# A change to a kernel

A Trainium2 kernel in raw Bass. Each change is traced through the code before it is run; then its result is given, and at the end why.

## The inputs

From the reference program:

~~~python
kernel_name = 'mk_adj_resnorm_d4_adj_r2_2f43be'
~~~

The reference program's inputs, by name, type and shape:

~~~text
x: float32 [128, 128, 384]
adj: bool [128, 128, 128]
L0_gnn_Wq: float32 [384, 384]
L0_gnn_bq: float32 [384]
L0_gnn_Wk: float32 [384, 384]
L0_gnn_bk: float32 [384]
L0_gnn_Wv: float32 [384, 384]
L0_gnn_bv: float32 [384]
L0_gnn_Wf: float32 [384, 384]
L0_gnn_bf: float32 [384]
L1_gnn_W: float32 [12, 384, 32]
L1_gnn_b: float32 [32]
L1_gnn_w_src: float32 [12, 32, 1]
L1_gnn_w_dst: float32 [12, 32, 1]
L1_gnn_H_w: float32 [384, 384]
L1_gnn_H_b: float32 [384]
L2_gnn_Wq: float32 [384, 384]
L2_gnn_bq: float32 [384]
L2_gnn_Wk: float32 [384, 384]
L2_gnn_bk: float32 [384]
L2_gnn_Wv: float32 [384, 384]
L2_gnn_bv: float32 [384]
L2_gnn_Wf: float32 [384, 384]
L2_gnn_bf: float32 [384]
L3_gnn_W: float32 [12, 384, 32]
L3_gnn_b: float32 [32]
L3_gnn_w_src: float32 [12, 32, 1]
L3_gnn_w_dst: float32 [12, 32, 1]
L3_gnn_H_w: float32 [384, 384]
L3_gnn_H_b: float32 [384]
~~~

## The kernel

This version passes the check below. Parts that the changes do not touch are left out, as marked.

~~~python
import concourse.bass as bass
from concourse import mybir
# ... lines 3 to 8 stand in the diff
    sd = np.zeros((128, 2, 3, 96), np.float32)
    for g in range(3):
        for a in range(12):
            sel[32 * g + a, 0, a, :] = 1.0
# ... lines 13 to 21 stand in the diff
    GH, DG = 12, 32
    NEG = -9000000000000000.0 * 8.0
    EPS = 1e-5
    U = 2 * N
    ctx = ExitStack()
    with ctx:
        def sb(name, shape, dt=f32):
            return ctx.enter_context(nc.sbuf_tensor(name, shape, dt))
        def sem(name):
            return ctx.enter_context(nc.semaphore(name))
        def sems(name, n):
            return [sem(f"{name}{i}") for i in range(n)]
# ... lines 34 to 71 stand in the diff
        thT = sb("thT", [128, KT, 128])
        sd = sb("sd", [96, 128], bf16)
# ... lines 74 to 110 stand in the diff
            return not isinstance(u, int) or u >= 0
        def dmas(u, par):
            return 8 * u + 16 - 8 * par
        def run(eng, period):
            def half(v):
                return None if v < 0 or v >= U else v // N
            for lo, hi, loop in ((0, 4, 0), (4, N, 1), (N, N + 2, 0), (N + 2, U, 1), (U, U + 2, 0)):
                if loop and hi > lo:
                    with eng.Fori(lo, hi - 1, 2) as u:
                        for par in range(2):
                            period(u + par if par else u, par, lo // N, lo // N, lo // N)
                else:
                    for u in range(lo, hi):
                        period(u, u % 2, half(u), half(u - 1), half(u - 2))
# ... lines 125 to 145 stand in the diff
                    if have(v - 2):
                        sp.wait_ge(g_xb, v - 1)
                        sp.wait_ge(p_xT, v - 1)
                    if ld == 1:
                        sp.wait_ge(s_st[par], dmas(v - N, par))
                    sp.dma_start(x[:, par, :], I["x"][v, :, :] if ld == 0 else mid[v - N, :, :]).then_inc(s_x[par], 16)
                    sp.wait_ge(s_const, 16 * 3)
                    if have(v - 2):
                        sp.wait_ge(a_nota, v - 1)
                    sp.dma_start(adj[:, par, :], I["adj"][v - ld * N, :, :]).then_inc(s_adj[par], 16)
                if stv is not None:
                    sp.wait_ge(s_const, 16 * 3)
                    sp.wait_ge(d_res, v - 3)
                    sp.dma_start(mid[v - 4, :, :] if stv == 0 else out[v - 4 - N, :, :], res[:, par, :]).then_inc(s_st[par], 16)
            def half(v):
                return None if v < 0 or v >= U else v // N
            for lo, hi, loop in ((0, 4, 0), (4, N, 1), (N, N + 4, 0), (N + 4, U, 1), (U, U + 4, 0)):
                if loop and hi > lo:
                    with sp.Fori(lo, hi - 1, 2) as v:
                        for par in range(2):
                            step(v + par if par else v, par, lo // N, lo // N)
                else:
                    for v in range(lo, hi):
                        step(v, v % 2, half(v), half(v - 4))
            for par in range(2):
                sp.wait_ge(s_st[par], dmas(U - 2 + par, par))
        @block.tensor
# ... lines 173 to 197 stand in the diff
                        if have(k - 1):
                            pe.wait_ge(a_ptG[t], k)
                        mm(Z[:, t * 512:(t + 1) * 512], sd[:, :], selb[:, 0, 4 * t:4 * t + 4, :],
                           start=True, stop=False)
                        for a in range(4 * t, 4 * t + 4):
                            last = mm(Z3[:, a, :], selb[:, 1, a, :], sd[:, :], start=False, stop=(a == 4 * t + 3))
                        last.then_inc(p_z[t], 1)
                if A is not None:
                    pe.wait_ge(a_xT, u + 1)
                    if have(k - 1):
                        pe.wait_ge(d_o, k)
                    for f in range(KT):
                        for t in range(KT):
                            last = mm(W0[:, f * 128:(f + 1) * 128], Wq[:, A, t, f * 128:(f + 1) * 128], xT[:, t, :],
                                      start=(t == 0), stop=(t == KT - 1))
                    last.then_inc(p_q, 1)
                    if have(j):
                        pe.wait_ge(d_y0, j + 1)
                    for f in range(KT):
                        for t in range(KT):
# ... lines 218 to 230 stand in the diff
                if A is not None:
                    pe.wait_ge(a_nb, u + 1)
                    if have(j):
                        pe.wait_ge(a_ptT, j + 1)
# ... lines 235 to 315 stand in the diff
                    av(nb[:, :], adj[:, par, :], ACT.Copy, scale=-NEG, bias=NEG).then_inc(a_nb, 1)
                if B is not None:
                    for t in range(3):
                        act.wait_ge(p_z[t], k + 1)
# ... lines 320 to 376 stand in the diff
            n_set = [0]
            def chained(ins):
# ... lines 379 to 398 stand in the diff
                dve.wait_ge(p_f, j + 1)
                dve.wait_ge(g_xb, j + 1)
                if have(j - 1):
                    dve.wait_ge(d_y, j)
                v.tensor_tensor(y0[:, :], W1[:, 0:D], xb[:, :], ALU.add).then_inc(d_y0, 1)
                dve.wait_ge(d_y0, j + 1)
                v.bn_stats(st[:, :], y0[:, :]).then_inc(d_st, 1)
                dve.wait_ge(s_setup, 1)
                dve.wait_ge(d_st, j + 1)
                v.bn_aggr(mv[:, :], st[:, :]).then_inc(d_mv, 1)
                dve.wait_ge(d_mv, j + 1)
                v.tensor_scalar(ve[:, :], mv[:, 1:2], EPS, None, ALU.add).then_inc(d_ve, 1)
            def y_norm(j, jp):
                dve.wait_ge(g_rs, j + 1)
                if have(j - 2):
# ... lines 414 to 438 stand in the diff
                        dve.wait_ge(a_nota, k + 1)
                        dve.wait_ge(d_L[t], k + 1)
# ... lines 441 to 488 stand in the diff
                    v.tensor_copy(sd[:, :], W2[0:96, 0:128]).then_inc(d_hi, 1)
                    dve.wait_ge(d_hi, j + 1)
                    v.tensor_tensor(sr[:, :], W2[0:96, 0:128], sd[:, :], ALU.subtract).then_inc(d_r1, 1)
                    dve.wait_ge(d_r1, j + 1)
                    v.tensor_copy(sm[:, :], sr[:, :]).then_inc(d_mid, 1)
                    v.tensor_copy(sd[32:64, :], sr[32:64, :]).then_inc(d_sp1, 1)
# ... lines 495 to 537 stand in the diff
                if F is not None:
                    pool.wait_ge(d_ve, j + 1)
                    g.tensor_tensor(rs[:, :], ve[:, :], mhalf[:, :], ALU.pow).then_inc(g_rs, 1)
                if A is not None:
                    pool.wait_ge(s_x[par], dmas(u, par))
# ... lines 543 to 557 stand in the diff
    from concourse.bass_utils import run_bass_kernel_spmd
    N = NGRAPH
    nc = bacc.Bacc("TRN2", target_bir_lowering=False, num_devices=1)
    arrays = {}
    for name, a in inputs.items():
# ... lines 563 to 565 left out
        if name.endswith(("bq", "bk", "w_src", "w_dst")):
            a = a.reshape(3, 128).T
# ... lines 568 to 571 left out
    mid = nc.dram_tensor("mid", (N, 128, 384), mybir.dt.float32, kind="Internal").ap()
    out = nc.dram_tensor("out", (N, 128, 384), mybir.dt.float32, kind="ExternalOutput").ap()
# ... lines 574 to 576 left out
~~~

## The check

Each version is built for the chip and then run in the instruction-level simulator with its race detector on. The run must end, and the outputs must be finite and agree with the reference within bounds. A version can fail by a data race, a semaphore race, a deadlock, NaN or inf, wrong values, a read of memory that it has not written, or a refusal by the build. The simulator fills memory that was never written with NaN and refuses most reads of bytes that still belong to an earlier tile. The race detector takes semaphore waits and drains, with what follows from them, as order. Queue order serves between TensorE's matmuls and transposes, except in the row-tile case below; on another engine it does not order a compute instruction's write after an earlier compute instruction's read, whatever the distance. It also counts as data races, when nothing orders them, two engines on one PSUM bank and 32-partition quadrant, reads included; two matmuls from different row tiles of one tiling mode into one bank and quadrant; and two Pool instructions in which different Q7 cores both read or both write the same 16 partitions, the cores being counted from each operand's start partition. A wait on an engine's compute instruction covers its earlier compute instructions. Most reads of SBUF or PSUM bytes last written under another tensor's name are refused, padding included.

## Change 1, to the kernel above

~~~diff
--- before.py
+++ after.py
@@ -3,6 +3,7 @@
 from contextlib import ExitStack
 NGRAPH = 128
 def _consts():
+    import ml_dtypes
     import numpy as np
     ident = np.eye(128, dtype=np.float32)
     sel = np.zeros((96, 2, 12, 128), np.float32)
@@ -13,9 +14,9 @@
             sel[32 * g + 12 + a, 1, a, :] = 1.0
             sd[32 * (a % 4):32 * (a % 4) + 32, 0, a // 4, 32 * g + a] = 1.0
             sd[32 * (a % 4):32 * (a % 4) + 32, 1, a // 4, 32 * g + 12 + a] = 1.0
-    return {"c_ident": ident, "c_sel": sel.reshape(96, -1), "c_sd": sd.reshape(128, -1)}
+    return {"c_ident": ident, "c_sel": sel.astype(ml_dtypes.bfloat16), "c_sd": sd.reshape(128, -1)}
 def build(nc, N, I, mid, out):
-    f32, bf16, u8 = mybir.dt.float32, mybir.dt.bfloat16, mybir.dt.uint8
+    f32, f32r, bf16, u8 = mybir.dt.float32, mybir.dt.float32r, mybir.dt.bfloat16, mybir.dt.uint8
     ALU, ACT, AX = mybir.AluOpType, mybir.ActivationFunctionType, mybir.AxisListType
     D, KT = 384, 3
     AH, DH = 6, 64
@@ -34,38 +35,40 @@
         Z = ctx.enter_context(nc.psum_tensor("Z", [128, GH * 128], f32))
         S = ctx.enter_context(nc.psum_tensor("S", [128, 1024], f32))
         W = [ctx.enter_context(nc.psum_tensor(f"W{i}", [128, 512], f32)) for i in range(3)]
-        Wq, Wk, Wv, Wf, Wg, Wh = [sb(n, [128, 2, KT, D]) for n in ("Wq", "Wk", "Wv", "Wf", "Wg", "Wh")]
+        Wq, Wk = [sb(n, [128, 2, KT, D]) for n in ("Wq", "Wk")]
+        Wv, Wf, Wg, Wh = [(sb(n + "h", [128, 2, KT, D], f32r), sb(n + "l", [128, 2, KT, D], f32r))
+                          for n in ("Wv", "Wf", "Wg", "Wh")]
+        stage = sb("stage", [128, 4, KT, D])
         bq, bk = sb("bq", [128, 2, KT]), sb("bk", [128, 2, KT])
         bv, bf, bg, bh = [sb(n, [128, 2, D]) for n in ("bv", "bf", "bg", "bh")]
         wsrc, wdst = sb("wsrc", [128, 2, KT]), sb("wdst", [128, 2, KT])
         Wsd = sb("Wsd", [128, 2, KT, 96])
         sdmask = sb("sdmask", [128, 2, KT, 96])
-        sdtmp = sb("sdtmp", [128, 2, KT, 96])
         ident = sb("ident", [128, 128])
         identb = sb("identb", [128, 128], bf16)
-        self32 = sb("self32", [96, 2 * GH * 128])
         selb = sb("selb", [96, 2, GH, 128], bf16)
         masked = sb("masked", [128, 1])
         mhalf = sb("mhalf", [128, 1])
+        eighth = sb("eighth", [128, AH])
         x = sb("x", [128, 2, D])
         adj = sb("adj", [128, 2, 128], u8)
         nota = sb("nota", [128, 2, 128], u8)
         nb = sb("nb", [128, 128], bf16)
         xb = sb("xb", [128, D])
         xT = sb("xT", [128, KT, 128])
+        xTh, xTl = sb("xTh", [128, KT, 128], f32r), sb("xTl", [128, KT, 128], f32r)
         qT, kT = sb("qT", [128, KT, 128]), sb("kT", [128, KT, 128])
-        va = sb("va", [128, AH, DH + 1])
+        va = sb("va", [128, D])
         mT = sb("mT", [128, AH])
         pT = sb("pT", [128, AH, 128])
         ptT = sb("ptT", [128, AH, 128])
-        rT = sb("rT", [128, AH])
-        cn = sb("cn", [128, D])
-        cT = sb("cT", [128, KT, 128])
+        bT, lT, rT = sb("bT", [128, AH]), sb("lT", [128, AH]), sb("rT", [128, AH])
+        cTh, cTl = sb("cTh", [128, KT, 128], f32r), sb("cTl", [128, KT, 128], f32r)
         y0 = sb("y0", [128, D])
         y = sb("y", [128, 2, D])
         st, mv, ve, rs = sb("st", [128, 6]), sb("mv", [128, 2]), sb("ve", [128, 1]), sb("rs", [128, 1])
-        yT = sb("yT", [128, KT, 128])
-        ha = sb("ha", [128, 2, GH, DG + 1])
+        yTh, yTl = sb("yTh", [128, KT, 128], f32r), sb("yTl", [128, KT, 128], f32r)
+        ha = sb("ha", [128, 2, D])
         th = sb("th", [128, D])
         gb = sb("gb", [128, D])
         gt = sb("gt", [128, 2, D])
@@ -74,37 +77,39 @@
         sr = sb("sr", [96, 128])
         sm = sb("sm", [96, 128], bf16)
         zw = sb("zw", [128, GH, 128])
+        sdtmp = zw[:, 0:6, 0:96].rearrange("p (s t) c -> p s t c", s=2)
         L = sb("L", [128, GH, 128])
         mG = sb("mG", [128, GH])
         ptG = sb("ptG", [128, GH, 128])
-        rG = sb("rG", [128, GH])
-        o, om, oe, oq, od = [sb(n, [128, D]) for n in ("o", "om", "oe", "oq", "od")]
+        lG, rG = sb("lG", [128, GH]), sb("rG", [128, GH])
+        oT = sb("oT", [128, KT, 128])
+        o, om, oe, oq, od, op, os_ = [sb(n, [128, D]) for n in ("o", "om", "oe", "oq", "od", "op", "os")]
         st2, mv2, ve2, rs2 = sb("st2", [128, 6]), sb("mv2", [128, 2]), sb("ve2", [128, 1]), sb("rs2", [128, 1])
         res = sb("res", [128, 2, D])
-        s_const, s_w0, s_w1 = (sem(n) for n in ("s_const", "s_w0", "s_w1"))
+        s_const = sem("s_const")
+        s_w, s_stage = sems("s_w", 2), sems("s_stage", 2)
+        s_split = sems("s_split", 2)
         s_x, s_adj, s_st = sems("s_x", 2), sems("s_adj", 2), sems("s_st", 2)
-        s_w = [s_w0, s_w1]
         s_setup, s_pset = sem("s_setup"), sem("s_pset")
-        p_xT, p_q, p_k, p_v, p_s, p_ptT, p_ctx, p_cT, p_f = (sem("p_" + n) for n in "xT q k v s ptT ctx cT f".split())
-        p_yT, p_h, p_g, p_thT, p_sd, p_av = (sem("p_" + n) for n in "yT h g thT sd av".split())
+        p_xT, p_q, p_k, p_v, p_s, p_ptT, p_ctx, p_f = (sem("p_" + n) for n in "xT q k v s ptT ctx f".split())
+        p_yT, p_h, p_g, p_thT, p_sd, p_av, p_o = (sem("p_" + n) for n in "yT h g thT sd av o".split())
         p_z, p_ptG = sems("p_z", 3), sems("p_ptG", 3)
-        a_xT, a_expT, a_ptT, a_cT, a_yT, a_th, a_gt, a_thT, a_e = (sem("a_" + n) for n in "xT expT ptT cT yT th gt thT e".split())
-        a_nb, a_nota = sem("a_nb"), sem("a_nota")
+        a_xT, a_xTh, a_expT, a_ptT, a_cTh, a_yTh, a_th, a_gt, a_thT, a_oT, a_e = (
+            sem("a_" + n) for n in "xT xTh expT ptT cTh yTh th gt thT oT e".split())
+        a_nb, a_nota, a_q, a_k = sem("a_nb"), sem("a_nota"), sem("a_q"), sem("a_k")
         a_w, a_expG, a_ptG = sems("a_w", 3), sems("a_expG", 3), sems("a_ptG", 3)
-        d_q, d_k, d_v, d_mT, d_subT, d_rT, d_cn = (sem("d_" + n) for n in "q k v mT subT rT cn".split())
+        d_xTl, d_yTl, d_cTl, d_v, d_mT, d_rT = (sem("d_" + n) for n in "xTl yTl cTl v mT rT".split())
         d_y0, d_st, d_mv, d_ve, d_y = (sem("d_" + n) for n in "y0 st mv ve y".split())
         d_h, d_gb, d_hi, d_r1, d_mid, d_sp1, d_sd = (sem("d_" + n) for n in "h gb hi r1 mid sp1 sd".split())
         d_L, d_pred, d_mG = sems("d_L", 3), sems("d_pred", 3), sems("d_mG", 3)
-        d_rG, d_o, d_om, d_oq, d_od, d_ou, d_os, d_st2, d_mv2, d_ve2, d_res = (
-            sem("d_" + n) for n in "rG o om oq od ou os st2 mv2 ve2 res".split())
-        g_xb, g_rs, g_rs2 = (sem("g_" + n) for n in "xb rs rs2".split())
-        g_sub = sems("g_sub", 3)
+        d_rG, d_o, d_om, d_oq, d_od, d_os, d_st2, d_mv2, d_ve2, d_res = (
+            sem("d_" + n) for n in "rG o om oq od os st2 mv2 ve2 res".split())
+        g_xb, g_rs, g_rs2, g_bT, g_op, g_ou = (sem("g_" + n) for n in "xb rs rs2 bT op ou".split())
+        g_pn = sems("g_pn", 2)
         W0, W1, W2 = W
         S4 = S[:, :].rearrange("p (b c) -> p b c", b=2)[:, :, 0:384].rearrange("p b (j k) -> p b j k", j=3)
         Z3 = Z[:, :].rearrange("p (a m) -> p a m", m=128)
         t3 = lambda ap: ap[:, 0:D].rearrange("p (t n) -> p t n", t=KT)
-        ctxP = W1[:, 0:AH * (DH + 1)].rearrange("p (h d) -> p h d", h=AH)
-        avP = W0[:, 0:GH * (DG + 1)].rearrange("p (a e) -> p a e", a=GH)
         slots = lambda ap: ap[:, :, :].rearrange("p (b j) k -> p b j k", b=2)
         bc = lambda ap, n: ap.unsqueeze(len(ap.shape)).to_broadcast(list(ap.shape) + [n])
         def have(u):
@@ -125,21 +130,25 @@
         block = ctx.enter_context(nc.Block())
         @block.sync
         def _(sp):
-            for dst, src in ((ident[:, :], I["c_ident"]), (self32[:, :], I["c_sel"]),
+            for dst, src in ((ident[:, :], I["c_ident"]), (selb[:, :, :, :], I["c_sel"]),
                              (sdmask[:, :, :, :].rearrange("p a t c -> p (a t c)"), I["c_sd"])):
                 sp.dma_start(dst, src).then_inc(s_const, 16)
             for i in range(2):
                 A_, G_ = f"L{2 * i}_gnn_", f"L{2 * i + 1}_gnn_"
-                for t_, n_ in ((Wq, A_ + "Wq"), (Wk, A_ + "Wk"), (Wv, A_ + "Wv"), (Wf, A_ + "Wf"), (Wh, G_ + "H_wT")):
+                for t_, n_ in ((Wq, A_ + "Wq"), (Wk, A_ + "Wk")):
                     sp.dma_start(t_[:, i, :, :], I[n_].rearrange("(t p) n -> p t n", p=128)).then_inc(s_w[i], 16)
-                for t in range(KT):
-                    sp.dma_start(Wg[:, i, t, :].rearrange("p (a e) -> p a e", a=GH),
-                                 I[G_ + "W"][:, t * 128:(t + 1) * 128, :].rearrange("a p e -> p a e")).then_inc(s_w[i], 16)
                 for t_, n_ in ((bv, A_ + "bv"), (bf, A_ + "bf"), (bh, G_ + "H_b")):
                     sp.dma_start(t_[:, i, :], I[n_].partition_broadcast(128)).then_inc(s_w[i], 16)
                 sp.dma_start(bg[:, i, 0:DG], I[G_ + "b"].partition_broadcast(128)).then_inc(s_w[i], 16)
                 for t_, n_ in ((bq, A_ + "bq"), (bk, A_ + "bk"), (wsrc, G_ + "w_src"), (wdst, G_ + "w_dst")):
                     sp.dma_start(t_[:, i, :], I[n_]).then_inc(s_w[i], 16)
+                if i == 1:
+                    sp.wait_ge(s_split[0], 1)
+                for c, n_ in ((0, A_ + "Wv"), (1, A_ + "Wf"), (3, G_ + "H_wT")):
+                    sp.dma_start(stage[:, c, :, :], I[n_].rearrange("(t p) n -> p t n", p=128)).then_inc(s_stage[i], 16)
+                for t in range(KT):
+                    sp.dma_start(stage[:, 2, t, :].rearrange("p (a e) -> p a e", a=GH),
+                                 I[G_ + "W"][:, t * 128:(t + 1) * 128, :].rearrange("a p e -> p a e")).then_inc(s_stage[i], 16)
             def step(v, par, ld, stv):
                 if ld is not None:
                     sp.wait_ge(s_const, 16 * 3)
@@ -173,25 +182,33 @@
         def _(pe):
             mm, tr = nc.tensor.matmul, nc.tensor.transpose
             pe.wait_ge(s_setup, 1)
-            pe.wait_ge(s_w0, 16 * 16)
-            pe.wait_ge(s_w1, 16 * 16)
-            def x_transpose(v, par):
-                pe.wait_ge(s_x[par], dmas(v, par))
-                if have(v - 2):
-                    pe.wait_ge(d_r1, v - 1)
+            pe.wait_ge(s_w[0], 16 * 10)
+            pe.wait_ge(s_split[0], 1)
+            def split3(ps, xh, xl, w, i):
                 for t in range(KT):
-                    last = tr(W2[:, t * 128:(t + 1) * 128], x[:, par, t * 128:(t + 1) * 128], ident[:, :])
-                last.then_inc(p_xT, 1)
+                    mm(ps, xh[:, t, :], w[0][:, i, t, :], start=(t == 0), stop=False)
+                    mm(ps, xh[:, t, :], w[1][:, i, t, :], start=False, stop=False)
+                    last = mm(ps, xl[:, t, :], w[0][:, i, t, :], start=False, stop=(t == KT - 1))
+                return last
             def period(u, par, A, F, B):
                 j, k = u - 1, u - 2
                 jp = 1 - par
                 if A is not None:
-                    x_transpose(u, par)
-                if F is not None:
-                    pe.wait_ge(a_cT, j + 1)
+                    pe.wait_ge(s_x[par], dmas(u, par))
+                    if have(u - 2):
+                        pe.wait_ge(d_r1, u - 1)
                     for t in range(KT):
-                        last = mm(W1[:, 0:D], cT[:, t, :], Wf[:, F, t, :], start=(t == 0), stop=(t == KT - 1))
-                    last.then_inc(p_f, 1)
+                        last = tr(W2[:, t * 128:(t + 1) * 128], x[:, par, t * 128:(t + 1) * 128], ident[:, :])
+                    last.then_inc(p_xT, 1)
+                if F is not None:
+                    pe.wait_ge(a_cTh, j + 1)
+                    pe.wait_ge(d_cTl, j + 1)
+                    split3(W1[:, 0:D], cTh, cTl, Wf, F).then_inc(p_f, 1)
+                if have(k - 1):
+                    pe.wait_ge(a_oT, k)
+                    for t in range(KT):
+                        last = tr(W0[:, t * 128:(t + 1) * 128], oT[:, t, :], ident[:, :])
+                    last.then_inc(p_o, 1)
                 if B is not None:
                     pe.wait_ge(d_sd, k + 1)
                     for t in range(3):
@@ -218,13 +235,15 @@
                             last = mm(W1[:, f * 128:(f + 1) * 128], Wk[:, A, t, f * 128:(f + 1) * 128], xT[:, t, :],
                                       start=(t == 0), stop=(t == KT - 1))
                     last.then_inc(p_k, 1)
-                    for t in range(KT):
-                        last = mm(W2[:, 0:D], xT[:, t, :], Wv[:, A, t, :], start=(t == 0), stop=(t == KT - 1))
-                    last.then_inc(p_v, 1)
+                    pe.wait_ge(a_xTh, u + 1)
+                    pe.wait_ge(d_xTl, u + 1)
+                    if A == 1:
+                        pe.wait_ge(s_split[1], 1)
+                    split3(W2[:, 0:D], xTh, xTl, Wv, A).then_inc(p_v, 1)
                 if F is not None:
                     pe.wait_ge(d_y, j + 1)
                     if A is not None:
-                        pe.wait_ge(d_q, u + 1)
+                        pe.wait_ge(a_q, u + 1)
                     for t in range(KT):
                         last = tr(W0[:, t * 128:(t + 1) * 128], y[:, jp, t * 128:(t + 1) * 128], ident[:, :])
                     last.then_inc(p_yT, 1)
@@ -235,81 +254,85 @@
                     for b in range(2):
                         mm(S[:, b * 512:b * 512 + 384], identb[:, :],
                            nb[:, :].unsqueeze(1).to_broadcast([128, 3, 128]), start=True, stop=False)
-                    pe.wait_ge(d_q, u + 1)
-                    pe.wait_ge(d_k, u + 1)
+                    pe.wait_ge(a_q, u + 1)
+                    pe.wait_ge(a_k, u + 1)
                     for f in range(KT):
                         for b in range(2):
                             last = mm(S[:, b * 512 + f * 128:b * 512 + f * 128 + 128], qT[64 * b:64 * b + 64, f, :],
                                       kT[64 * b:64 * b + 64, f, :], start=False, stop=(f == KT - 1))
                     last.then_inc(p_s, 1)
                 if F is not None:
-                    pe.wait_ge(a_yT, j + 1)
+                    pe.wait_ge(a_yTh, j + 1)
+                    pe.wait_ge(d_yTl, j + 1)
                     if A is not None:
-                        pe.wait_ge(d_k, u + 1)
-                    for t in range(KT):
-                        last = mm(W1[:, 0:D], yT[:, t, :], Wg[:, F, t, :], start=(t == 0), stop=(t == KT - 1))
-                    last.then_inc(p_h, 1)
+                        pe.wait_ge(a_k, u + 1)
+                    split3(W1[:, 0:D], yTh, yTl, Wg, F).then_inc(p_h, 1)
                     if A is not None:
                         pe.wait_ge(d_v, u + 1)
-                    for t in range(KT):
-                        last = mm(W2[:, 0:D], yT[:, t, :], Wh[:, F, t, :], start=(t == 0), stop=(t == KT - 1))
-                    last.then_inc(p_g, 1)
-                if A is not None:
-                    pe.wait_ge(a_expT, u + 1)
-                    for h in range(AH):
-                        last = tr(S4[:, h // 3, h % 3, :], pT[:, h, :], ident[:, :])
-                    last.then_inc(p_ptT, 1)
-                if F is not None:
+                    split3(W2[:, 0:D], yTh, yTl, Wh, F).then_inc(p_g, 1)
                     pe.wait_ge(a_th, j + 1)
                     for t in range(KT):
                         last = tr(W0[:, t * 128:(t + 1) * 128], th[:, t * 128:(t + 1) * 128], ident[:, :])
                     last.then_inc(p_thT, 1)
                 if A is not None:
-                    pe.wait_ge(a_ptT, u + 1)
-                    if F is not None:
-                        pe.wait_ge(d_h, j + 1)
-                    for s in range(AH):
-                        h = 2 * (s % 3) + s // 3
-                        last = mm(ctxP[:, h, :], ptT[:, s, :], va[:, h, :], start=True, stop=True)
-                    last.then_inc(p_ctx, 1)
+                    for b in range(2):
+                        pe.wait_ge(g_pn[b], u + 1)
+                        for i in range(3):
+                            last = tr(S4[:, b, i, :], pT[:, 3 * b + i, :], ident[:, :])
+                    last.then_inc(p_ptT, 1)
                 if F is not None:
                     pe.wait_ge(a_thT, j + 1)
                     pe.wait_ge(d_gb, j + 1)
                     for t in range(KT):
                         last = mm(W2[0:96, 0:128], Wsd[:, F, t, :], thT[:, t, :], start=(t == 0), stop=(t == KT - 1))
                     last.then_inc(p_sd, 1)
+                if A is not None:
+                    pe.wait_ge(a_ptT, u + 1)
+                    if F is not None:
+                        pe.wait_ge(a_th, j + 1)
+                    for f in range(KT):
+                        for b in range(2):
+                            h = 2 * f + b
+                            last = mm(W1[64 * b:64 * b + 64, f * 128:(f + 1) * 128], va[:, h * DH:(h + 1) * DH],
+                                      ptT[:, 3 * b + f, :], start=True, stop=True)
+                    last.then_inc(p_ctx, 1)
                 if B is not None:
                     for t in range(3):
                         pe.wait_ge(a_expG[t], k + 1)
                         for a in range(4 * t, 4 * t + 4):
                             last = tr(Z3[:, a, :], L[:, a, :], ident[:, :])
                         last.then_inc(p_ptG[t], 1)
-                if A is not None:
-                    pe.wait_ge(d_cn, u + 1)
-                    for t in range(KT):
-                        last = tr(W1[:, t * 128:(t + 1) * 128], cn[:, t * 128:(t + 1) * 128], ident[:, :])
-                    last.then_inc(p_cT, 1)
-                if B is not None:
                     if F is not None:
                         pe.wait_ge(a_thT, j + 1)
                     for t in range(3):
                         pe.wait_ge(a_ptG[t], k + 1)
-                        for a in range(4 * t, 4 * t + 4):
-                            last = mm(avP[:, a, :], ptG[:, a, :], ha[:, par, a, :], start=True, stop=True)
+                        for i in range(4):
+                            a = 4 * t + i
+                            last = mm(W0[32 * i:32 * i + 32, t * 128:(t + 1) * 128], ha[:, par, a * DG:(a + 1) * DG],
+                                      ptG[:, a, :], start=True, stop=True)
                     last.then_inc(p_av, 1)
             run(pe, period)
+            pe.wait_ge(a_oT, U)
+            for t in range(KT):
+                last = tr(W0[:, t * 128:(t + 1) * 128], oT[:, t, :], ident[:, :])
+            last.then_inc(p_o, 1)
         @block.scalar
         def _(act):
             av = nc.scalar.activation
-            def x_transposed(v):
-                act.wait_ge(p_xT, v + 1)
-                if have(v - 1):
-                    act.wait_ge(p_v, v)
-                av(xT[:, :, :], t3(W2), ACT.Copy).then_inc(a_xT, 1)
+            def elu_exp(k):
+                act.wait_ge(d_om, k + 1)
+                if have(k - 1):
+                    act.wait_ge(d_oq, k)
+                av(oe[:, :], om[:, :], ACT.Exp).then_inc(a_e, 1)
             def period(u, par, A, F, B):
                 j, k = u - 1, u - 2
-                if A is not None:
-                    x_transposed(u)
+                jp = 1 - par
+                if A is not None:
+                    act.wait_ge(p_xT, u + 1)
+                    if have(u - 1):
+                        act.wait_ge(p_v, u)
+                    av(xTh[:, :, :], t3(W2), ACT.Copy).then_inc(a_xTh, 1)
+                    av(xT[:, :, :], t3(W2), ACT.Copy).then_inc(a_xT, 1)
                     act.wait_ge(s_adj[par], dmas(u, par))
                     if have(u - 1):
                         act.wait_ge(p_s, u)
@@ -320,57 +343,85 @@
                         if have(k - 1):
                             act.wait_ge(d_L[t], k)
                         av(zw[:, 4 * t:4 * t + 4, :], Z3[:, 4 * t:4 * t + 4, :], ACT.Copy, scale=0.2).then_inc(a_w[t], 1)
-                if F is not None:
+                if have(k - 1):
+                    elu_exp(k - 1)
+                if A is not None:
+                    act.wait_ge(p_q, u + 1)
+                    if have(u - 1):
+                        act.wait_ge(p_s, u)
+                    for f in range(KT):
+                        last = av(qT[:, f, :], W0[:, f * 128:(f + 1) * 128], ACT.Identity, bias=bq[:, A, f:f + 1])
+                    last.then_inc(a_q, 1)
+                    act.wait_ge(p_k, u + 1)
+                    for f in range(KT):
+                        last = av(kT[:, f, :], W1[:, f * 128:(f + 1) * 128], ACT.Identity, bias=bk[:, A, f:f + 1])
+                    last.then_inc(a_k, 1)
+                if F is not None:
+                    if have(j - 2):
+                        act.wait_ge(d_pred[2], j - 1)
+                    av(nota[:, jp, :], adj[:, jp, :], ACT.Copy, scale=-1.0, bias=1.0).then_inc(a_nota, 1)
                     act.wait_ge(p_yT, j + 1)
                     if have(j - 1):
                         act.wait_ge(p_g, j)
-                    av(yT[:, :, :], t3(W0), ACT.Copy).then_inc(a_yT, 1)
-                    if have(j - 2):
-                        act.wait_ge(d_pred[2], j - 1)
-                    av(nota[:, 1 - par, :], adj[:, 1 - par, :], ACT.Copy, scale=-1.0, bias=1.0).then_inc(a_nota, 1)
-                if A is not None:
-                    act.wait_ge(d_subT, u + 1)
-                    av(pT[:, :, :], pT[:, :, :], ACT.Exp, scale=DH ** -0.5).then_inc(a_expT, 1)
-                if F is not None:
-                    act.wait_ge(p_h, j + 1)
+                    av(yTh[:, :, :], t3(W0), ACT.Copy).then_inc(a_yTh, 1)
+                def exp_g(t):
+                    act.wait_ge(d_mG[t], k + 1)
+                    if t == 0 and have(k - 1):
+                        act.wait_ge(d_rG, k)
+                    for a in range(4 * t, 4 * t + 4):
+                        last = av(L[:, a, :], L[:, a, :], ACT.Exp, bias=mG[:, a:a + 1], accum_out=lG[:, a:a + 1])
+                    last.then_inc(a_expG[t], 1)
+                if B is not None:
+                    exp_g(0)
+                if A is not None:
+                    act.wait_ge(g_bT, u + 1)
+                    if have(u - 1):
+                        act.wait_ge(p_ptT, u)
+                    for s in range(AH):
+                        last = av(pT[:, s, :], S4[:, s // 3, s % 3, :], ACT.Exp, bias=bT[:, s:s + 1],
+                                  scale=DH ** -0.5, accum_out=lT[:, s:s + 1])
+                    last.then_inc(a_expT, 1)
+                if F is not None:
                     act.wait_ge(d_h, j + 1)
                     if have(j - 1):
                         act.wait_ge(p_thT, j)
                     av(th[:, :], W1[:, 0:D], ACT.Tanh).then_inc(a_th, 1)
-                    act.wait_ge(d_gb, j + 1)
-                    if have(j - 2):
-                        act.wait_ge(d_ou, j - 1)
-                    av(gt[:, 1 - par, :], gb[:, :], ACT.Tanh, scale=0.5).then_inc(a_gt, 1)
-                if A is not None:
-                    act.wait_ge(p_ptT, u + 1)
-                    if have(u - 1):
-                        act.wait_ge(p_ctx, u)
-                    av(slots(ptT), S4, ACT.Copy).then_inc(a_ptT, 1)
+                if B is not None:
+                    exp_g(1)
                 if F is not None:
                     act.wait_ge(p_thT, j + 1)
                     if have(j - 1):
                         act.wait_ge(p_sd, j)
                     av(thT[:, :, :], t3(W0), ACT.Copy).then_inc(a_thT, 1)
-                if B is not None:
-                    for t in range(3):
-                        act.wait_ge(g_sub[t], k + 1)
-                        av(L[:, 4 * t:4 * t + 4, :], L[:, 4 * t:4 * t + 4, :], ACT.Exp).then_inc(a_expG[t], 1)
+                if A is not None:
+                    act.wait_ge(p_ptT, u + 1)
+                    if have(u - 1):
+                        act.wait_ge(p_ctx, u)
+                    av(slots(ptT), S4, ACT.Copy).then_inc(a_ptT, 1)
+                if B is not None:
+                    exp_g(2)
+                if F is not None:
+                    act.wait_ge(d_gb, j + 1)
+                    if have(j - 2):
+                        act.wait_ge(g_op, j - 1)
+                    av(gt[:, jp, :], gb[:, :], ACT.Tanh, scale=0.5).then_inc(a_gt, 1)
+                if A is not None:
+                    act.wait_ge(p_ctx, u + 1)
+                    if have(u - 1):
+                        act.wait_ge(p_f, u)
+                    av(cTh[:, :, :], t3(W1), ACT.Copy).then_inc(a_cTh, 1)
+                if B is not None:
                     for t in range(3):
                         act.wait_ge(p_ptG[t], k + 1)
                         if have(k - 1):
                             act.wait_ge(p_av, k)
                         av(ptG[:, 4 * t:4 * t + 4, :], Z3[:, 4 * t:4 * t + 4, :], ACT.Copy).then_inc(a_ptG[t], 1)
-                if A is not None:
-                    act.wait_ge(p_cT, u + 1)
-                    if have(u - 1):
-                        act.wait_ge(p_f, u)
-                    av(cT[:, :, :], t3(W1), ACT.Copy).then_inc(a_cT, 1)
-                if B is not None:
-                    act.wait_ge(d_om, k + 1)
+                    act.wait_ge(p_av, k + 1)
                     if have(k - 1):
-                        act.wait_ge(d_oq, k)
-                    av(oe[:, :], om[:, :], ACT.Exp).then_inc(a_e, 1)
+                        act.wait_ge(p_o, k)
+                    av(oT[:, :, :], t3(W0), ACT.Copy).then_inc(a_oT, 1)
             run(act, period)
+            elu_exp(U - 1)
         @block.vector
         def _(dve):
             v = nc.vector
@@ -379,20 +430,26 @@
                 n_set[0] += 1
                 ins.then_inc(s_pset, 1)
                 dve.wait_ge(s_pset, n_set[0])
+            def split_weights(i):
+                dve.wait_ge(s_stage[i], 16 * 6)
+                for c, w in enumerate((Wv, Wf, Wg, Wh)):
+                    chained(v.tensor_copy(w[0][:, i, :, :], stage[:, c, :, :]))
+                for c, w in enumerate((Wv, Wf, Wg, Wh)):
+                    last = v.tensor_tensor(w[1][:, i, :, :], stage[:, c, :, :], w[0][:, i, :, :], ALU.subtract)
+                last.then_inc(s_split[i], 1)
             dve.wait_ge(s_const, 16 * 3)
-            dve.wait_ge(s_w0, 16 * 16)
-            dve.wait_ge(s_w1, 16 * 16)
             chained(v.tensor_copy(identb[:, :], ident[:, :]))
-            chained(v.tensor_copy(selb[:, :, :, :].rearrange("p s a m -> p (s a m)"), self32[:, :]))
             for i in range(2):
+                dve.wait_ge(s_w[i], 16 * 10)
                 chained(v.tensor_tensor(sdtmp[:, 0, :, :], sdmask[:, 0, :, :], bc(wsrc[:, i, :], 96), ALU.mult))
                 chained(v.tensor_tensor(sdtmp[:, 1, :, :], sdmask[:, 1, :, :], bc(wdst[:, i, :], 96), ALU.mult))
                 chained(v.tensor_tensor(Wsd[:, i, :, :], sdtmp[:, 0, :, :], sdtmp[:, 1, :, :], ALU.add))
                 for c in range(1, GH):
                     chained(v.tensor_copy(bg[:, i, c * DG:(c + 1) * DG], bg[:, i, 0:DG]))
-            chained(v.memset(va[:, :, :], 1.0))
-            chained(v.memset(ha[:, :, :, :], 1.0))
+                if i == 0:
+                    split_weights(0)
             chained(v.memset(mhalf[:, :], -0.5))
+            chained(v.memset(eighth[:, :], DH ** -0.5))
             v.memset(masked[:, :], -999.0).then_inc(s_setup, 1)
             dve.wait_ge(s_setup, 1)
             def y_sum(j):
@@ -414,25 +471,64 @@
                     dve.wait_ge(d_os, j - 1)
                     dve.wait_ge(p_yT, j - 1)
                 v.tensor_scalar(y[:, jp, :], y0[:, :], mv[:, 0:1], rs[:, :], ALU.subtract, ALU.mult).then_inc(d_y, 1)
+            def weighted(k, par):
+                dve.wait_ge(a_expG[2], k + 1)
+                v.reciprocal(rG[:, :], lG[:, :]).then_inc(d_rG, 1)
+                dve.wait_ge(d_rG, k + 1)
+                dve.wait_ge(p_o, k + 1)
+                v.tensor_tensor(o[:, :].rearrange("p (a e) -> p a e", a=GH),
+                                W0[:, 0:D].rearrange("p (a e) -> p a e", a=GH), bc(rG[:, :], DG),
+                                ALU.mult).then_inc(d_o, 1)
+                dve.wait_ge(d_o, k + 1)
+                if have(k - 1):
+                    dve.wait_ge(a_e, k)
+                v.tensor_scalar(om[:, :], o[:, :], 0.0, None, ALU.min).then_inc(d_om, 1)
+            def elu(k, par):
+                dve.wait_ge(a_e, k + 1)
+                v.scalar_tensor_tensor(oq[:, :], o[:, :], 0.0, oe[:, :], ALU.max, ALU.add).then_inc(d_oq, 1)
+                dve.wait_ge(d_oq, k + 1)
+                if have(k - 1):
+                    dve.wait_ge(g_ou, k)
+                v.scalar_tensor_tensor(od[:, :], oq[:, :], 1.0, y[:, par, :], ALU.subtract, ALU.subtract)\
+                 .then_inc(d_od, 1)
+            def gated(k, par):
+                dve.wait_ge(g_ou, k + 1)
+                v.scalar_tensor_tensor(os_[:, :], y[:, par, :], 4.0, op[:, :], ALU.mult, ALU.add).then_inc(d_os, 1)
+                dve.wait_ge(d_os, k + 1)
+                v.bn_stats(st2[:, :], os_[:, :]).then_inc(d_st2, 1)
+                dve.wait_ge(s_setup, 1)
+                dve.wait_ge(d_st2, k + 1)
+                v.bn_aggr(mv2[:, :], st2[:, :]).then_inc(d_mv2, 1)
+                dve.wait_ge(d_mv2, k + 1)
+                v.tensor_scalar(ve2[:, :], mv2[:, 1:2], 4.0 * EPS, None, ALU.add).then_inc(d_ve2, 1)
+            def stored(k, par):
+                dve.wait_ge(g_rs2, k + 1)
+                if have(k - 2):
+                    dve.wait_ge(s_st[par], dmas(k - 2, par))
+                v.tensor_scalar(res[:, par, :], os_[:, :], mv2[:, 0:1], rs2[:, :], ALU.subtract, ALU.mult)\
+                 .then_inc(d_res, 1)
             def period(u, par, A, F, B):
                 j, k = u - 1, u - 2
                 jp = 1 - par
+                last = k - 1 if have(k - 1) else None
+                if A is not None:
+                    dve.wait_ge(a_xT, u + 1)
+                    v.tensor_tensor(xTl[:, :, :], t3(W2), xTh[:, :, :], ALU.subtract).then_inc(d_xTl, 1)
                 if F is not None:
                     y_sum(j)
-                if k is not None and B is not None:
+                if last is not None:
+                    weighted(last, jp)
+                if F is not None:
+                    y_norm(j, jp)
+                if B is not None:
                     for t in range(3):
                         dve.wait_ge(a_w[t], k + 1)
                         if have(k - 1):
                             dve.wait_ge(p_ptG[t], k)
                         v.tensor_tensor(L[:, 4 * t:4 * t + 4, :], Z3[:, 4 * t:4 * t + 4, :],
                                         zw[:, 4 * t:4 * t + 4, :], ALU.max).then_inc(d_L[t], 1)
-                if F is not None:
-                    y_norm(j, jp)
-                if A is not None:
-                    dve.wait_ge(p_q, u + 1)
-                    if have(u - 1):
-                        dve.wait_ge(p_s, u)
-                    v.tensor_tensor(qT[:, :, :], t3(W0), bc(bq[:, A, :], 128), ALU.add).then_inc(d_q, 1)
+                if last is not None:
+                    elu(last, jp)
                 if B is not None:
                     for t in range(3):
                         dve.wait_ge(s_setup, 1)
@@ -441,48 +537,43 @@
                         v.copy_predicated(L[:, 4 * t:4 * t + 4, :],
                                           nota[:, par, :].unsqueeze(1).to_broadcast([128, 4, 128]),
                                           masked[:, :].unsqueeze(1).to_broadcast([128, 4, 128])).then_inc(d_pred[t], 1)
-                if A is not None:
-                    dve.wait_ge(p_k, u + 1)
-                    v.tensor_tensor(kT[:, :, :], t3(W1), bc(bk[:, A, :], 128), ALU.add).then_inc(d_k, 1)
-                if B is not None:
-                    for t in range(3):
-                        dve.wait_ge(d_pred[t], k + 1)
-                        if have(k - 1):
-                            dve.wait_ge(g_sub[t], k)
-                        v.tensor_reduce(mG[:, 4 * t:4 * t + 4], L[:, 4 * t:4 * t + 4, :], AX.X, ALU.max)\
-                         .then_inc(d_mG[t], 1)
+                        if t > 0:
+                            row_max(k, t - 1)
+                    row_max(k, 2)
+                if F is not None:
+                    dve.wait_ge(a_yTh, j + 1)
+                    if have(j - 1):
+                        dve.wait_ge(p_g, j)
+                    v.tensor_tensor(yTl[:, :, :], t3(W0), yTh[:, :, :], ALU.subtract).then_inc(d_yTl, 1)
                 if A is not None:
                     dve.wait_ge(p_v, u + 1)
                     if have(u - 1):
                         dve.wait_ge(p_ctx, u)
-                    v.tensor_tensor(va[:, :, 0:DH], W2[:, 0:D].rearrange("p (h d) -> p h d", h=AH),
-                                    bv[:, A, :].rearrange("p (h d) -> p h d", h=AH), ALU.add).then_inc(d_v, 1)
+                    v.tensor_tensor(va[:, :], W2[:, 0:D], bv[:, A, :], ALU.add).then_inc(d_v, 1)
                     dve.wait_ge(p_s, u + 1)
-                    v.tensor_reduce(mT[:, :].rearrange("p (b j) -> p b j", b=2), S4, AX.X, ALU.max).then_inc(d_mT, 1)
-                    dve.wait_ge(d_mT, u + 1)
-                    if have(u - 1):
-                        dve.wait_ge(p_ptT, u)
-                    v.tensor_tensor(slots(pT), S4, bc(mT[:, :].rearrange("p (b j) -> p b j", b=2), 128),
-                                    ALU.subtract).then_inc(d_subT, 1)
+                    if have(u - 1):
+                        dve.wait_ge(g_bT, u)
+                    v.tensor_reduce(mT[:, :].rearrange("p (b j) -> p b j", b=2), S4, AX.X, ALU.max, negate=True)\
+                     .then_inc(d_mT, 1)
+                if last is not None:
+                    gated(last, jp)
                 if F is not None:
                     dve.wait_ge(p_h, j + 1)
                     if have(j - 2):
                         dve.wait_ge(p_av, j - 1)
-                    v.tensor_tensor(ha[:, jp, :, 0:DG], W1[:, 0:D].rearrange("p (a e) -> p a e", a=GH),
-                                    bg[:, F, :].rearrange("p (a e) -> p a e", a=GH), ALU.add).then_inc(d_h, 1)
+                    v.tensor_tensor(ha[:, jp, :], W1[:, 0:D], bg[:, F, :], ALU.add).then_inc(d_h, 1)
+                if last is not None:
+                    stored(last, jp)
+                if A is not None:
+                    dve.wait_ge(a_expT, u + 1)
+                    if have(u - 1):
+                        dve.wait_ge(g_pn[1], u)
+                    v.reciprocal(rT[:, :], lT[:, :]).then_inc(d_rT, 1)
+                if F is not None:
                     dve.wait_ge(p_g, j + 1)
                     if have(j - 1):
                         dve.wait_ge(a_gt, j)
                     v.tensor_tensor(gb[:, :], W2[:, 0:D], bh[:, F, :], ALU.add).then_inc(d_gb, 1)
-                if A is not None:
-                    dve.wait_ge(p_ctx, u + 1)
-                    v.reciprocal(rT[:, :].unsqueeze(2), ctxP[:, :, DH:DH + 1]).then_inc(d_rT, 1)
-                    dve.wait_ge(d_rT, u + 1)
-                    if have(u - 1):
-                        dve.wait_ge(p_cT, u)
-                    v.tensor_tensor(cn[:, :].rearrange("p (h d) -> p h d", h=AH), ctxP[:, :, 0:DH],
-                                    bc(rT[:, :], DH), ALU.mult).then_inc(d_cn, 1)
-                if F is not None:
                     dve.wait_ge(p_sd, j + 1)
                     if have(j - 1):
                         dve.wait_ge(p_z[2], j)
@@ -495,43 +586,37 @@
                     dve.wait_ge(d_mid, j + 1)
                     dve.wait_ge(d_sp1, j + 1)
                     v.tensor_tensor(sd[64:96, :], sr[64:96, :], sm[64:96, :], ALU.subtract).then_inc(d_sd, 1)
-                if B is not None:
-                    dve.wait_ge(p_av, k + 1)
-                    v.reciprocal(rG[:, :].unsqueeze(2), avP[:, :, DG:DG + 1]).then_inc(d_rG, 1)
-                    dve.wait_ge(d_rG, k + 1)
-                    v.tensor_tensor(o[:, :].rearrange("p (a e) -> p a e", a=GH), avP[:, :, 0:DG], bc(rG[:, :], DG),
-                                    ALU.mult).then_inc(d_o, 1)
-                    dve.wait_ge(d_o, k + 1)
-                    if have(k - 1):
-                        dve.wait_ge(a_e, k)
-                    v.tensor_scalar(om[:, :], o[:, :], 0.0, None, ALU.min).then_inc(d_om, 1)
-                    dve.wait_ge(a_e, k + 1)
-                    v.scalar_tensor_tensor(oq[:, :], o[:, :], 0.0, oe[:, :], ALU.max, ALU.add).then_inc(d_oq, 1)
-                    dve.wait_ge(d_oq, k + 1)
-                    v.scalar_tensor_tensor(od[:, :], oq[:, :], 1.0, y[:, par, :], ALU.subtract, ALU.subtract)\
-                     .then_inc(d_od, 1)
-                    dve.wait_ge(d_od, k + 1)
-                    dve.wait_ge(a_gt, k + 1)
-                    v.scalar_tensor_tensor(oq[:, :], gt[:, par, :], 1.0, od[:, :], ALU.add, ALU.mult).then_inc(d_ou, 1)
-                    dve.wait_ge(d_ou, k + 1)
-                    v.scalar_tensor_tensor(od[:, :], y[:, par, :], 4.0, oq[:, :], ALU.mult, ALU.add).then_inc(d_os, 1)
-                    dve.wait_ge(d_os, k + 1)
-                    v.bn_stats(st2[:, :], od[:, :]).then_inc(d_st2, 1)
-                    dve.wait_ge(s_setup, 1)
-                    dve.wait_ge(d_st2, k + 1)
-                    v.bn_aggr(mv2[:, :], st2[:, :]).then_inc(d_mv2, 1)
-                    dve.wait_ge(d_mv2, k + 1)
-                    v.tensor_scalar(ve2[:, :], mv2[:, 1:2], 4.0 * EPS, None, ALU.add).then_inc(d_ve2, 1)
-                    dve.wait_ge(g_rs2, k + 1)
-                    if have(k - 2):
-                        dve.wait_ge(s_st[par], dmas(k - 2, par))
-                    v.tensor_scalar(res[:, par, :], od[:, :], mv2[:, 0:1], rs2[:, :], ALU.subtract, ALU.mult)\
-                     .then_inc(d_res, 1)
+                if A is not None:
+                    dve.wait_ge(a_cTh, u + 1)
+                    if have(u - 1):
+                        dve.wait_ge(p_f, u)
+                    v.tensor_tensor(cTl[:, :, :], t3(W1), cTh[:, :, :], ALU.subtract).then_inc(d_cTl, 1)
+                if isinstance(u, int) and u == 2:
+                    split_weights(1)
+            def row_max(k, t):
+                dve.wait_ge(d_pred[t], k + 1)
+                if have(k - 1):
+                    dve.wait_ge(a_expG[t], k)
+                v.tensor_reduce(mG[:, 4 * t:4 * t + 4], L[:, 4 * t:4 * t + 4, :], AX.X, ALU.max, negate=True)\
+                 .then_inc(d_mG[t], 1)
             run(dve, period)
+            for step in (weighted, elu, gated, stored):
+                step(U - 1, (U - 1) % 2)
         @block.gpsimd
         def _(pool):
             g = nc.gpsimd
             pool.wait_ge(s_setup, 1)
+            def gate(k, par):
+                pool.wait_ge(a_gt, k + 1)
+                pool.wait_ge(d_od, k + 1)
+                if have(k - 1):
+                    pool.wait_ge(d_os, k)
+                g.tensor_tensor(op[:, :], gt[:, par, :], od[:, :], ALU.mult).then_inc(g_op, 1)
+                pool.wait_ge(g_op, k + 1)
+                g.tensor_tensor(op[:, :], op[:, :], od[:, :], ALU.add).then_inc(g_ou, 1)
+            def rstd_out(k):
+                pool.wait_ge(d_ve2, k + 1)
+                g.tensor_tensor(rs2[:, :], ve2[:, :], mhalf[:, :], ALU.pow).then_inc(g_rs2, 1)
             def period(u, par, A, F, B):
                 j, k = u - 1, u - 2
                 jp = 1 - par
@@ -543,15 +628,23 @@
                     if have(u - 1):
                         pool.wait_ge(d_y0, u)
                     g.tensor_tensor(xb[:, :], x[:, par, :], bf[:, A, :], ALU.add).then_inc(g_xb, 1)
-                if B is not None:
-                    for t in range(3):
-                        pool.wait_ge(d_mG[t], k + 1)
-                        g.tensor_tensor(L[:, 4 * t:4 * t + 4, :], L[:, 4 * t:4 * t + 4, :],
-                                        bc(mG[:, 4 * t:4 * t + 4], 128), ALU.subtract).then_inc(g_sub[t], 1)
-                if B is not None:
-                    pool.wait_ge(d_ve2, k + 1)
-                    g.tensor_tensor(rs2[:, :], ve2[:, :], mhalf[:, :], ALU.pow).then_inc(g_rs2, 1)
+                if have(k - 1):
+                    gate(k - 1, jp)
+                if A is not None:
+                    pool.wait_ge(d_mT, u + 1)
+                    if have(u - 1):
+                        pool.wait_ge(a_expT, u)
+                    g.tensor_tensor(bT[:, :], mT[:, :], eighth[:, :], ALU.mult).then_inc(g_bT, 1)
+                if have(k - 1):
+                    rstd_out(k - 1)
+                if A is not None:
+                    pool.wait_ge(d_rT, u + 1)
+                    for b in range(2):
+                        g.tensor_tensor(pT[:, 3 * b:3 * b + 3, :], pT[:, 3 * b:3 * b + 3, :],
+                                        bc(rT[:, 3 * b:3 * b + 3], 128), ALU.mult).then_inc(g_pn[b], 1)
             run(pool, period)
+            gate(U - 1, (U - 1) % 2)
+            rstd_out(U - 1)
 def kernel(**inputs):
     import numpy as np
     import concourse.bacc as bacc
~~~

### Trace

1. The hunks in order.
   - `_consts`: `c_sel` becomes bf16 and 4-D.
   - Buffers: `Wv`, `Wf`, `Wg`, `Wh` become f32r high/low pairs. `stage`, `eighth`, `xTh`/`xTl`, `cTh`/`cTl`, `yTh`/`yTl`, `bT`, `lT`, `lG`, `oT`, `op` and `os_` are new. `sdtmp` becomes a view of `zw`. `y` stays `[128, 2, D]`.
   - Semaphores: `s_stage`, `s_split`, `g_pn`, `g_bT`, `g_op`, `g_ou`, `a_q`, `a_k`, `p_o`, `a_oT` and others.
   - SP: loads through `stage`.
   - PE: `split3`; the context and `av` products come out transposed; `oT` is transposed back into W0 one period later.
   - ACT: makes `qT` and `kT`, exponentials with `accum_out`, and `elu_exp(k - 1)`.
   - DVE: `split_weights`; the tail of block B is split into `weighted`, `elu`, `gated`, `stored`, run for `last = k - 1`.
   - Pool: `gate`, `rstd_out`, `bT`, and scaling of `pT`.

2. Space. Weights: Wq and Wk 18432, eight split halves 73728, `stage` 18432, biases and small vectors 12384, `Wsd` and `sdmask` 4608, `ident`/`identb`/`selb` 6912, three scalars 32. That gives 134528. From `x` to `ptT`: 20760, giving 155288. `bT`/`lT`/`rT`, `cTh`/`cTl`, `y0`, `y`, statistics, `yTh`/`yTl` and `ha` bring 169224. `th`, `gb`, `gt`, `thT`, `sd`, `sr`, `sm` bring 177928. `zw`, `L`, `ptG` and the small G vectors bring 196504. `oT`, seven D-wide buffers, statistics and `res` bring 211904 bytes. Rounding small tensors to 32 bytes adds 352, giving 212256. The Trainium skill's SBUF page leaves about 208 KiB, 212992 bytes. It fits by about 600 bytes. PSUM stays at 3 + 2 + 3 = 8 banks.

3. Setup counts. Per layer `s_w[i]` receives 2 + 3 + 1 + 4 = 10 DMAs, and the waits ask 16 * 10. `s_stage[i]` receives 3 + 3 = 6, and the wait asks 16 * 6. Could SP's `wait_ge(s_split[0], 1)` block DVE? The `s_w[1]` loads are issued before it, and `split_weights(0)` runs at `i == 0`. The setup finishes. `sdtmp` bytes are written and read by DVE in chained steps under the name `zw`; ACT first writes `zw` after `p_z`, which follows `s_setup`.

4. Operands. The f32r tiles are all written by DVE or ACT, and each `split3` product has both operands f32r. `xTl` takes one PSUM input. The `av` output starts at partitions 0, 32, 64 and 96 with M = 32, which are column tiles; the context output starts at 0 and 64 with M = 64. The Trainium skill's TensorE page allows these starts. Each is a start/stop matmul, so a cleared written-bit harms nothing. How left-out lines of `kernel` give `c_sel` its DRAM dtype cannot be read here.

5. Layout. Head h = 2f + b lands at W1 partitions 64b, columns f*128, which is feature h*64 + d. Slot 3b + f of `ptT` holds that head. Head a = 4t + i lands in W0 likewise. The values agree.

6. W1 and W2 hand-overs. The x transpose at u = 1 overwrites W2 that DVE read for `va`. PE had waited for `g_pn` at u = 0, which follows `d_rT`, which follows `d_v` in DVE order. The `f` product waits for `a_cTh` and `d_cTl`; `h` waits for `a_k`. At u = U, `g` into W2 follows `d_sd >= U - 1`. All ordered.

7. W0 hand-over. The `q` product in period u waits `d_o >= k`, which `weighted(k - 1)` supplies early in the same DVE period, after `p_o`. PE issues the `p_o` transposes before `q`. No cycle arises there. At u = U + 1 the `av` product follows `a_expG`, hence `d_mG`, hence DVE's read in `weighted`.

8. The delayed DVE tail. In period u, j = u - 1, k = u - 2, `last` = u - 3. The order is `y_sum(j)`, `weighted(last, jp)`, `y_norm(j, jp)`, L maxima, `elu(last, jp)`, predication, `yTl`, `va`, `mT`, `gated(last, jp)`. Question: `y` has two slots, and items u - 1 and u - 3 share slot jp; does `y_norm` overwrite what `elu` and `gated` still read? The guard in `y_norm` is unchanged: `if have(j - 2):`, then `dve.wait_ge(d_os, j - 1)`. With j - 2 = u - 3 it demands the `d_os` increment of item `last`.

9. Who raises `d_os`: only `v.scalar_tensor_tensor(os_[:, :], y[:, par, :], 4.0, op[:, :], ALU.mult, ALU.add).then_inc(d_os, 1)` in `gated`, one per item, on DVE.
   - u = 0, 1, 2: k - 1 = -3, -2, -1, so `last` is None and `d_os` = 0. `y_norm` runs with j = 0 and 1, where `have(j - 2)` is false, so nothing blocks.
   - u = 3: k = 1, `last` = 0, j = 2. `weighted(0, 0)` runs. `y_norm(2, 0)` meets `have(0)` true and waits `d_os >= 1`, while `d_os` = 0. The `gated(0, 0)` call that would raise it is later in the same DVE stream.
   - A middle trip, u = 10: the wait would ask 8, with gated items 0..6 giving 7. The shortfall of one is permanent.
   
   The old code ran item k's whole tail in period u = k + 2, so at u = 3 item 0 had already given `d_os` = 1.

10. Can anything free DVE at u = 3? The engine's stream is in order, and no other engine increments `d_os`. Pool's `gate(0)` waits on `d_od`, which comes from `elu(0)`, also behind the stuck wait. PE stops at `d_y >= 3`, ACT soon after. Earlier stages reach u = 3: `a_expG[2] >= 1` needs period 2 work, and `p_o >= 1` the `oT` copy and PE's early work in period 3.

11. Other reuse: `op` waits `d_os`, `od` waits `g_ou`, `gt` waits `g_op >= j - 1`, `rT` waits `g_pn[1]`, `bT` waits `a_expT`, `lT` is covered by `g_bT` behind DVE's reciprocal. These close.

12. Weighing. The hang is certain on every schedule and falls in the unrolled period 3, before any output is stored. No race or refusal was found ahead of it; the unseen dtype lines and thin SBUF margin are the only doubts. The forecast is that the run stops with DVE waiting on `d_os` for an increment of its own.

Verdict before the run: it deadlocks (chance of passing: 3 in 100).

### Result

The version deadlocked.

~~~text
DeadlockException: Deadlock detected!
simulate(): machine quiescent with 7 timeline(s) still parked — deadlock:
  Core 0: DVE waits for an instruction of its own.
  The program has branches, so an instruction said to be still to come may never run.
  Core 0: DVE is stuck at I-3105 (EventSemaphore, just before kernel.py:473): d_os (Sem192) is 0 and must be >= 1. DVE I-3151 (TensorScalarPtr, kernel.py:496) would add 1, but comes 28 instructions after this wait, on the same engine; 9 more instructions would add to it.
  Core 0: PL is stuck at I-4075 (TensorTensor, kernel.py:614): d_od (Sem191) is 0 and must be >= 1. DVE I-3119 (TensorScalarPtr, kernel.py:492) would add 1, but comes 9 instructions after I-3105, where DVE is stuck; 9 more instructions would add to it.
  Core 0: PE is stuck at I-701 (EventSemaphore, just before kernel.py:248): d_y (Sem170) is 2 and must be >= 3. DVE I-3106 (TensorScalarPtr, kernel.py:473) would add 1, but comes 1 instruction after I-3105, where DVE is stuck; 7 more instructions would add to it.
  Core 0: SP is stuck at I-4293 (FusedRegOps, just before kernel.py:168): d_res (Sem196) is 0 and must be >= 1. DVE I-3163 (TensorScalarPtr, kernel.py:508) would add 1, but comes 35 instructions after I-3105, where DVE is stuck; 9 more instructions would add to it.
  Core 0: ACT is stuck at I-2162 (EventSemaphore, just before kernel.py:366): p_yT (Sem123) is 2 and must be >= 3. PE I-704 (Matmult, kernel.py:248) would add 1, but comes 3 instructions after I-701, where PE is stuck; 7 more instructions would add to it.
~~~

## Trying a fix

Steps 8 to 10 found this fault: DVE is stuck in `y_norm` on `d_os` (0, needs 1), and `gated` raises it 28 instructions later. The repair must run `elu` and `gated` before `y_norm`; a third `y` slot, 1536 bytes, exceeds step 2's margin.

~~~diff
--- before.py
+++ after.py
@@ -519,6 +519,4 @@
                 if last is not None:
                     weighted(last, jp)
-                if F is not None:
-                    y_norm(j, jp)
                 if B is not None:
                     for t in range(3):
@@ -530,4 +528,7 @@
                 if last is not None:
                     elu(last, jp)
+                    gated(last, jp)
+                if F is not None:
+                    y_norm(j, jp)
                 if B is not None:
                     for t in range(3):
@@ -556,6 +557,4 @@
                     v.tensor_reduce(mT[:, :].rearrange("p (b j) -> p b j", b=2), S4, AX.X, ALU.max, negate=True)\
                      .then_inc(d_mT, 1)
-                if last is not None:
-                    gated(last, jp)
                 if F is not None:
                     dve.wait_ge(p_h, j + 1)
~~~

Now `gated(last, jp)` raises `d_os` to j - 1 before `y_norm` asks for it. The new risk is a cycle through `a_w`, `a_e` or `g_ou`: ACT and PE reach these before needing this period's `d_y`, and Pool's `gate` precedes its `d_mT` wait. `stored` keeps its place, and no count or space total changes. Later periods and the second half have not yet run, so a hidden race remains the main doubt. Chance of passing: 85 in 100.

The patched version passed the check.

The run confirms that the order closes with values in bounds; on a chip it was not run. The patch cures the fault. Its "must run `elu` and `gated` before `y_norm`" is too strong: only their reads of `y` have to precede the overwrite. One other way, not run, is to write 4y early into `os_`, which is free there, so that `gated` need not read `y`. `elu` would still have to read `y` first, or take it from `os_`, and the guard would follow the last read. Given up: `y_norm` beside ACT's exponential, and the work that stood between `elu` and `gated` beside Pool's `gate`; `y_norm` also follows the L maxima.

## Why change 1 failed

The deciding rule comes from the code: a wait cannot be met by an increment that lies later in its own in-order stream. The Trainium skill's PSUM page calls VectorE's queue strict FIFO, so a chip would hang too (not run). Before the change, the whole tail of item k ran in period k + 2, so the guard's increment had been issued a period ahead.

The trace in hindsight. The forecast was right, and so was the cause. Step 9 decided it, and step 10 also matches the message. The space total of step 2 recounts to 211904 bytes before rounding. The first result settles the build doubt: the program was built and simulated, so the thin SBUF margin and the unseen DRAM dtype of `c_sel` stopped nothing. It left open the values of step 5 and the orders of steps 6, 7 and 11 beyond period 3. The patched version, which passed, ran those periods with the detector on and its outputs agreed within bounds.

To carry over. When a pipeline stage is moved to a later period, recount each wait on that stage's semaphores in the same engine's stream. At every trip where the guard is active, the first included, the increment that it needs must stand ahead of it in that stream.
